# A change to a kernel

A Trainium2 kernel in raw Bass. Each change is traced through the code before it is run; then its result is given, and at the end why.

## The inputs

The reference program's inputs, by name, type and shape:

~~~text
x: float32 [128, 64, 128]
ctx_1024: float32 [128, 64, 128]
L0_attn_Wq: float32 [128, 1024]
L0_attn_bq: float32 [1024]
L0_attn_Wk: float32 [128, 1024]
L0_attn_bk: float32 [1024]
L0_attn_Wv: float32 [128, 1024]
L0_attn_bv: float32 [1024]
L0_attn_Wproj: float32 [1024, 128]
L0_attn_bproj: float32 [128]
L0_attn_wq_feat: float32 [64, 32]
L0_attn_wk_feat: float32 [64, 32]
L0_xattn_Wq: float32 [128, 128]
L0_xattn_bq: float32 [128]
L0_xattn_Wk: float32 [128, 128]
L0_xattn_bk: float32 [128]
L0_xattn_Wv: float32 [128, 128]
L0_xattn_bv: float32 [128]
L0_xattn_Wo: float32 [128, 128]
L0_xattn_bo: float32 [128]
L0_ffn_W_fc: float32 [512, 128]
L0_ffn_ln_w: float32 [512]
L0_ffn_ln_b: float32 [512]
L0_ffn_W_proj: float32 [128, 512]
~~~

## The kernel

This version passes the check below. Parts that the changes do not touch are left out, as marked.

~~~python
import numpy as np
import concourse.bass as bass
from concourse import mybir
from contextlib import ExitStack
NB = 128
T = 64
D = 128
# ... lines 8 to 14 stand in the diff
    def wait_ge(self, sem, value):
# ... lines 16 to 42 stand in the diff
flip3@1 up0@1 up1@1 up2@1 up3@1 st3@2 stat@1 turn0+@1 ap3@2 turn1+@1 turn2+@1 turn3+@1 down0@1 down1@1 down2@1 down3@1 st3@1 ap3@1
"""
def step(word):
    word, _, lag = word.partition("@")
    on_act, word = word.endswith("+"), word.rstrip("+")
    name = word if word in WHOLE else word.rstrip("0123456789")
    return name, int(word[len(name):] or 0), int(lag or 0), on_act
def plan():
    at = []
    for name, t, n, on_act in map(step, HEAD.split()):
        at.append((name, n, t, on_act))
    for n in range(1, NG - 1):
        for name, t, lag, on_act in map(step, PERIOD.split()):
            if 0 <= n - lag < NG:
                at.append((name, n - lag, t, on_act))
    for name, t, n, on_act in map(step, TAIL.split()):
        at.append((name, NG - n, t, on_act))
    return at
def decoder_kernel(nc, a, out):
# ... lines 62 to 65 left out
    two = range(2)
    with ExitStack() as ctx:
        def sb(name, cols, dt=F32, parts=128):
            return ctx.enter_context(nc.sbuf_tensor(name, [parts, cols], dt))
        def sem(name):
            return ctx.enter_context(nc.semaphore("s_" + name))
        PLAN = plan()
        flipped = {s for name, s, t, _ in PLAN if name == "flip"}
        by_pe = sorted({s for name, s, t, _ in PLAN if name == "turn"})
        split = {s for name, s, t, _ in PLAN if name == "cs"}
        bank = [ctx.enter_context(nc.psum_tensor(f"bank{i}", [128, 512], F32)) for i in range(8)]
        full = [sem(f"bank{i}_full") for i in range(8)]
        empty = [sem(f"bank{i}_empty") for i in range(8)]
        uses = {}
# ... lines 80 to 82 left out
        def filled(name, s, t=0):
            b, n = uses[name, s, t]
            return full[b], n
        def emptied(name, s, t=0):
            b, n = uses[name, s, t]
            return empty[b], n
        pack, PT, kp = sb("pack", 4096), [sb(f"PT{i}", 2048) for i in two], sb("kp", 2048)
# ... lines 90 to 96 left out
        bvblk, nb, sel = PT[0][:, 0:1024], PT[0][:, 1024:1152], PT[0][:, 1152:1280]
        bpj, bo = row1[0:1, 0:128], row1[0:1, 128:256]
        fq, fk, bqT, bkT, ind = [small1[:, SMALL1[i]:SMALL1[i + 1]] for i in range(5)]
        ident, lnw, xWq, xWk, xWv, xWo, xbv, xbq, xbk, jm, bm, spr = [small2[:, SMALL2[i]:SMALL2[i + 1]] for i in range(12)]
        xWall = small2[:, SMALL2[2]:SMALL2[6]]
        ones16 = PT[1][:, 512:640].bitcast(F16)
        ones, mhalf = PT[1][:, 512:640], sb("mhalf", 4)
        Mh, Ml = sb("Mh", 2048, F16), sb("Ml", 2048, F16)
        Wqf, Wkf = [(sb(f"W{k}fh", 512, F16), sb(f"W{k}fl", 512, F16)) for k in "qk"]
        qb = sb("qb", 4)
        nbeta, biasA, bias2, bias3 = sb("nbeta", 128), sb("biasA", 128), sb("bias2", 128), sb("bias3", 128)
        tfc, tpj = sb("tfc", 512, F16), sb("tpj", 512, F16)
        Sneg, nr = small1[:, 0:128], sb("nr", 4)
# ... lines 110 to 116 stand in the diff
        xWh, xWl = sb("xWh", 512, F16), sb("xWl", 512, F16)
        xWqh, xWkh, xWvh, xWoh = [xWh[:, 128 * i:128 * i + 128] for i in range(4)]
        xWql, xWkl, xWvl, xWol = [xWl[:, 128 * i:128 * i + 128] for i in range(4)]
        cxs = sb("cxs", 1024, F16)
        Vblk, OT = [sb(f"Vblk{i}", 2048) for i in two], [sb(f"OT{i}", 512) for i in two]
        Qh, Ql, Kh, Kl = [sb(n, 512, F16) for n in ("Qh", "Ql", "Kh", "Kl")]
        mx, Mrow = [sb(f"mx{i}", 64) for i in two], [sb(f"Mrow{i}", 128, F16, 64) for i in two]
        rs, cn, cT = [sb(f"rs{i}", 32) for i in two], [sb(f"cn{i}", 256) for i in two], [sb(f"cT{i}", 256) for i in two]
        cs = [sb(f"cs{i}", 512, F16) for i in two]
# ... lines 126 to 131 left out
        st, mv, ve, rstd = [{k: sb(n + k, c) for k in "1234"} for n, c in (("st", 24), ("mv", 8), ("ve", 4), ("rstd", 4))]
        V3 = [v[:, :].rearrange("p (n c) -> p n c", c=32) for v in Vblk]
        s_small1, s_WkT, s_WqT, s_Wvp, s_small2, s_Wff, s_bv = [sem(n + "_loaded") for n in ("small1", "WkT", "WqT", "Wvp", "small2", "Wff", "bv")]
        s_xT, s_sel = sem("xT_loaded"), sem("sel")
        s_xs, s_cx = [sem(f"xs{i}_loaded") for i in two], sem("cxT_loaded")
        s_mrow = [sem(f"M{i}_spread") for i in two]
        s_y = [sem(f"y{i}_stored") for i in two]
        s_const, s_zero = sem("constants"), sem("zeros")
        s_hi = {k: sem(k + "_hi") for k in ("wq", "wk")}
# ... lines 141 to 147 stand in the diff
        s_qp, s_kp = [sem(f"Q{i}_packed") for i in two], [sem(f"K{i}_packed") for i in two]
        s_nr, s_ms, s_x2c = sem("mean_rstd"), sem("mean_part"), sem("x2_less_mean")
        s_ch, s_cl, s_cn, s_cT = sem("c_hi"), sem("c_lo"), sem("c_normal"), sem("c_turned")
        s_xwh, s_xwl = sem("xW_hi"), sem("xW_lo")
        s_cxh, s_cxl = sem("ctx_hi"), sem("ctx_lo")
        s_x1h, s_x1l, s_x1T = sem("x1_hi"), sem("x1_lo"), sem("x1_transposed")
        s_x2h, s_x2l, s_x2T = sem("x2_hi"), sem("x2_lo"), sem("x2_transposed")
        s_x2hp, s_tpw, s_ly = sem("x2_hi_by_pe"), sem("W_proj_scaled"), sem("last_y")
        s_gs, s_gh, s_gl, s_gT = sem("g_scaled"), sem("g_hi"), sem("g_lo"), [sem(f"g{t}_transposed") for t in range(4)]
# ... lines 157 to 164 stand in the diff
            w = Passed(e)
            fills = dict(FILL)
            def start(name, s, t=0):
                b, n = uses[name, s, t]
                if n > 1:
                    w.wait_ge(empty[b], n - 1)
                for _ in range(fills.pop((name, s, t), 0)):
                    if s == 0:
                        w.wait_ge(s_const, 1)
                        e.matmul(bank[b][:, 0:256], ones16[:, 0:128], ones16, start=True, stop=True)
                    else:
                        e.matmul(bank[b][:, :], tpj[:, 0:128], tfc[:, :], start=True, stop=True)
                return bank[b], full[b]
# ... lines 178 to 192 left out
            def mh(c2):
# ... lines 194 to 196 left out
                for k in range(4):
                    for c in range(2 * c2, 2 * c2 + 2):
                        r = slice(64 * (c % 2), 64 * (c % 2) + 64)
                        i = 4 * c2 + k
                        m = e.matmul(bank[uses["mh", 0, c][0]][:, tile(k)], WvT[r, tile(i)], Wpj[r, tile(i)], start=True, stop=True)
                        if k == 3:
                            m.then_inc(filled("mh", 0, c)[0], 1)
            def acc(name, lhs, rhs, row, n):
# ... lines 205 to 210 left out
                if name == "biasA":
                    w.wait_ge(s_sel, 1)
                    w.wait_ge(*emptied("nbeta", 0))
                elif name == "nbeta":
                    w.wait_ge(s_Wvp, 16)
                elif name == "bias2":
                    w.wait_ge(s_small2, 16)
# ... lines 218 to 222 left out
            def gam():
                bk, done = start("gam", 0)
                w.wait_ge(s_rows, 4)
                e.matmul(bk[:, 0:2], ones[:, :], colsum[:, :], start=True, stop=True).then_inc(done, 1)
            def sbar():
# ... lines 228 to 232 left out
            def kexp(s, t):
                bk, done = start("k", s, t)
                w.wait_ge(s_xl, s + 1)
                w.wait_ge(*emptied("wk", 0))
# ... lines 237 to 239 left out
            def qexp(s, g_):
                bk, done = start("q", s, g_)
                w.wait_ge(s_xl, s + 1)
                w.wait_ge(*emptied("wq", 0))
                e.matmul(bk[:, :], Wqf[0][:, tile(g_)], xh[s % 2][:, :], start=True, stop=False)
                e.matmul(bk[:, :], Wqf[0][:, tile(g_)], xl[s % 2][:, :], start=False, stop=False)
                e.matmul(bk[:, :], Wqf[1][:, tile(g_)], xh[s % 2][:, :], start=False, stop=True).then_inc(done, 1)
            def ksum(s):
                bk, done = start("ks", s)
# ... lines 249 to 278 stand in the diff
                w.wait_ge(s_xs[s % 2], 16 * (s // 2 + 1))
                w.wait_ge(*emptied("k", s, t))
                e.matmul(bk[:, :], xs[s % 2][r0:r0 + 64, tile(t)], kp[r0:r0 + 64, tile(t, 512)], start=True, stop=True).then_inc(done, 1)
            def cmat(s, b):
                bk, done = start("c", s, b)
                if s == 0 and b == 0:
                    for i in range(4):
                        w.wait_ge(*emptied("mh", 0, i))
                w.wait_ge(*emptied("g", s, b))
                for g_ in range(4):
                    for G, M in ((Gh, Mh), (Gl, Mh), (Gh, Ml)):
                        for j in range(4):
# ... lines 291 to 313 stand in the diff
                    w.wait_ge(s_ln["1"], 4 * s + t + 1)
                    m = e.transpose(bk[:, tile(t)], x1[s % 2][:, tile(t)], ident[:, :])
                m.then_inc(done, 1)
            def kproj(s):
                bk, done = start("kproj", s)
# ... lines 319 to 323 left out
            def qproj(s):
                bk, done = start("qproj", s)
                if s in flipped:
                    w.wait_ge(*emptied("flip", s))
# ... lines 328 to 334 left out
            def vproj(s):
# ... lines 336 to 343 left out
            def score(s, tp):
# ... lines 345 to 350 left out
                for t2 in two:
                    for g_ in range(4):
                        for j in range(4):
                            bk, done = start("score", s, 4 * tp + j)
                            rows = slice(32 * j, 32 * j + 31)
# ... lines 356 to 361 left out
            def rows(s):
                bk, done = start("rows", s)
                for i in range(8):
                    w.wait_ge(*emptied("score", s, i))
                e.transpose(bk[0:64, 0:128], mx[s % 2][:, :], ident[:, :]).then_inc(done, 1)
            def prob(s, tp):
# ... lines 368 to 371 left out
                for t2 in two:
                    for g_ in range(4):
                        for j in range(4):
                            bk, done = start("prob", s, 4 * tp + j)
                            rows = slice(32 * j, 32 * j + 32)
# ... lines 377 to 382 left out
            def pv(s, tp):
# ... lines 384 to 388 left out
                for t2 in two:
                    for hh in range(H):
                        g_, j = hh // 4, hh % 4
                        c0 = 512 * j + 256 * t2 + 64 * g_
# ... lines 393 to 395 left out
            def proj(s, tp):
# ... lines 397 to 409 left out
            def flip3(s):
# ... lines 411 to 416 left out
            def up(s, t):
                bk, done = start("up", s, t)
                w.wait_ge(s_prep, 5)
                if s in by_pe:
                    w.wait_ge(*emptied("flip3", s, t // 2))
# ... lines 422 to 425 left out
            def turn(s, t):
                bk, done = start("turn", s, t)
                w.wait_ge(*emptied("up", s, t))
# ... lines 429 to 431 left out
            def down(s, t):
                bk, done = start("down", s, t)
                if s in by_pe:
                    w.wait_ge(s_tpw, 1)
                    w.wait_ge(*emptied("turn", s, t))
# ... lines 437 to 444 left out
            for name, s, t, on_act in PLAN:
# ... lines 446 to 453 left out
                elif name == "biasA":
                    acc("biasA", sel, nb, bpj, 1)
                elif name == "bias2":
                    acc("bias2", xbv, xWo, bo, 1)
                elif name == "nbeta":
                    acc("nbeta", bvblk, Wpj, None, 8)
                elif name == "gam":
                    gam()
                elif name == "bias3":
# ... lines 463 to 472 stand in the diff
            def copy(name, s, t, dst, parts=128, cols=512, scale=1.0, shape=None):
                bk = bank[uses[name, s, t][0]][0:parts, 0:cols]
                w.wait_ge(*filled(name, s, t))
                src = bk if shape is None else bk.rearrange(shape, k=4)
                e.activation(dst, src, ACT.Copy, scale=scale).then_inc(emptied(name, s, t)[0], 1)
            def hi(name, dst):
                w.wait_ge(*filled(name, 0))
                e.activation(dst[:, :], bank[uses[name, 0, 0][0]][:, :], ACT.Copy).then_inc(s_hi[name], 1)
            def mh(c2):
                for c in range(2 * c2, 2 * c2 + 2):
                    o = Mh[:, :].rearrange("p (c k a n) -> p c k a n", c=2, k=4, a=2)[:, c // 2, :, c % 2, :]
                    w.wait_ge(*filled("mh", 0, c))
                    e.activation(o, bank[uses["mh", 0, c][0]][:, :].rearrange("p (k n) -> p k n", k=4), ACT.Copy, scale=1 / GS).then_inc(s_mhh, 1)
            def nbeta_():
                w.wait_ge(*filled("nbeta", 0))
                e.activation(nb, bank[uses["nbeta", 0, 0][0]][:, 0:128], ACT.Copy)
                copy("nbeta", 0, 0, nbeta[:, :], cols=128, scale=-1e-6)
            def kexp(s, t):
# ... lines 491 to 493 left out
                e.activation(kp[:, tile(t, 512)], bank[uses["k", s, t][0]][:, :], ACT.Exp).then_inc(emptied("k", s, t)[0], 1)
            def qexp(s, g_):
                w.wait_ge(*filled("q", s, g_))
                w.wait_ge(*emptied("wb", 0))
# ... lines 498 to 507 stand in the diff
                elif s > 0:
                    w.wait_ge(*filled("c", s - 1, b + 4))
                w.wait_ge(*filled("g", s, b))
                e.activation(Gh[b % 4][:, :], bank[uses["g", s, b][0]][:, :], ACT.Copy, scale=GS).then_inc(s_gth, 1)
            def cmat(s, b):
                if s > 0:
                    w.wait_ge(*filled("o", s - 1, b // 2))
                copy("c", s, b, Cb[b][:, :])
            def xw():
                w.wait_ge(s_small2, 16)
                e.activation(xWh[:, :], xWall, ACT.Copy).then_inc(s_xwh, 1)
            def x1hi(s):
# ... lines 520 to 522 left out
                e.activation(x1s[:, 0:512], x1[s % 2][:, :], ACT.Copy).then_inc(s_x1h, 1)
            def flip(s):
                if s > 0:
                    w.wait_ge(*filled("qproj", s - 1))
                copy("flip", s, 0, x1T[:, :])
            def kproj(s):
                w.wait_ge(s_small2, 16)
                if s > 0:
                    w.wait_ge(s_kp[(s - 1) % 2], 48 * ((s - 1) // 2 + 1))
                w.wait_ge(*filled("kproj", s))
                e.activation(Kh[:, :], bank[uses["kproj", s, 0][0]][:, :], ACT.Identity, bias=xbk[:, 0:1]).then_inc(s_kh, 1)
            def qproj(s):
                w.wait_ge(s_small2, 16)
                if s > 0:
                    w.wait_ge(s_qp[(s - 1) % 2], 48 * ((s - 1) // 2 + 1))
                w.wait_ge(*filled("qproj", s))
                e.activation(Qh[:, :], bank[uses["qproj", s, 0][0]][:, :], ACT.Identity, bias=xbq[:, 0:1]).then_inc(s_qh, 1)
            def vproj(s):
                p = s % 2
                w.wait_ge(s_zero, ZEROS)
                if s > 1:
                    w.wait_ge(*filled("pv", s - 2, 1))
                w.wait_ge(*filled("vproj", s))
                b3 = bank[uses["vproj", s, 0][0]][:, :].rearrange("p (n c) -> p n c", c=8)
                e.activation(V3[p][0:64, :, 0:8], b3[0:64], ACT.Copy)
                e.activation(V3[p][64:128, :, 9:17], b3[64:128], ACT.Copy).then_inc(emptied("vproj", s)[0], 1)
            def rows(s):
# ... lines 550 to 552 left out
            def prob(s, tp):
                w.wait_ge(*filled("prob", s, 4 * tp))
                if s > 0:
                    w.wait_ge(*filled("pv", s - 1, tp))
                else:
                    w.wait_ge(*emptied("biasA", 0))
                    w.wait_ge(*emptied("bias2", 0))
                    w.wait_ge(*emptied("nbeta", 0))
# ... lines 561 to 563 left out
                    e.activation(PT[tp][:, tile(j, 512)], bank[uses["prob", s, i][0]][:, :], ACT.Exp, scale=SM).then_inc(emptied("prob", s, i)[0], 1)
            def chi(s, tp):
                w.wait_ge(s_cT, 2 * s + tp + 1)
                if s > 0:
                    w.wait_ge(*filled("proj", s - 1, tp))
                e.activation(cs[tp][:, 0:256], cT[tp][:, :], ACT.Copy).then_inc(s_ch, 1)
            def flip3(s):
                if s > 0:
                    w.wait_ge(*filled("up", s - 1, 3))
                for h in two:
                    w.wait_ge(*filled("flip3", s, h))
                    e.activation(x2T[:, tile(h, 256)], bank[uses["flip3", s, h][0]][:, 0:256], ACT.Copy).then_inc(s_x2hp, 1)
            def up(s, t):
                w.wait_ge(*filled("up", s, t))
                if s == 0:
                    w.wait_ge(*emptied("bias3", 0))
                    w.wait_ge(*emptied("sbar", 0))
                elif s - 1 in by_pe:
                    w.wait_ge(*filled("turn", s - 1, t))
                else:
                    w.wait_ge(s_gl, 4 * s - 3 + t)
                e.activation(g[t][:, :], bank[uses["up", s, t][0]][:, :], ACT.Gelu).then_inc(emptied("up", s, t)[0], 1)
            def turn(s, t):
                if s > 0:
                    w.wait_ge(*filled("down", s - 1, t))
# ... lines 589 to 596 left out
            for name, s, t, on_act in PLAN:
# ... lines 598 to 609 left out
                elif name in ("biasA", "bias2", "bias3"):
                    copy(name, 0, 0, {"biasA": biasA, "bias2": bias2, "bias3": bias3}[name][:, :], cols=128)
                elif name == "sbar":
                    for k in ("wq", "wk", "wb"):
                        w.wait_ge(*emptied(k, 0))
                    copy("sbar", 0, 0, Sneg, cols=128, scale=-1.0)
                elif name == "nbeta":
                    nbeta_()
                elif name in ("kproj", "qproj", "vproj", "rows", "flip3"):
# ... lines 619 to 626 stand in the diff
            w = Passed(e)
            def constants_():
                e.memset(ones[:, :], 1.0).then_inc(s_const, 1)
                e.memset(mhalf[:, :], -0.5).then_inc(s_const, 1)
                e.memset(KSz[:, :], 0.0).then_inc(s_const, 1)
            def lo(name, dst):
                w.wait_ge(s_hi[name], 1)
                e.tensor_tensor(dst[1][:, :], bank[uses[name, 0, 0][0]][:, :], dst[0][:, :], ALU.subtract).then_inc(emptied(name, 0)[0], 1)
            def xw():
                w.wait_ge(s_xwh, 1)
                w.wait_ge(s_small2, 16)
                e.tensor_tensor(xWl[:, :], xWall, xWh[:, :], ALU.subtract).then_inc(s_xwl, 1)
            def mh(c2):
                for c in range(2 * c2, 2 * c2 + 2):
                    hi, lo_ = [v[:, :].rearrange("p (c k a n) -> p c k a n", c=2, k=4, a=2)[:, c // 2, :, c % 2, :] for v in (Mh, Ml)]
                    w.wait_ge(s_mhh, c + 1)
                    e.scalar_tensor_tensor(lo_, bank[uses["mh", 0, c][0]][:, :].rearrange("p (k n) -> p k n", k=4), 1 / GS, hi,
                                           ALU.mult, ALU.subtract).then_inc(emptied("mh", 0, c)[0], 1)
# ... lines 645 to 651 stand in the diff
            def gam():
                bk = bank[uses["gam", 0, 0][0]]
                w.wait_ge(s_Wff, 32)
                w.wait_ge(s_small2, 16)
                for n, W in enumerate((Wfc, Wpr)):
                    e.tensor_reduce(colsum[:, n:n + 1], W[:, :], AX.X, ALU.add, apply_absolute_value=True).then_inc(s_rows, 2)
                w.wait_ge(*filled("gam", 0))
                e.tensor_scalar(hg[:, 0:2], bk[:, 0:2], 1.0 / 65536, 1e-6, ALU.mult, ALU.add).then_inc(emptied("gam", 0)[0], 1)
                w.wait_ge(*emptied("gam", 0))
                e.tensor_scalar(hg[:, 2:4], hg[:, 0:2], -0.5, None, ALU.mult).then_inc(s_prep, 1)
                w.wait_ge(s_prep, 1)
                e.tensor_scalar(hg[:, 0:2], hg[:, 0:2], 0.5, None, ALU.mult).then_inc(s_rows, 1)
# ... lines 664 to 667 left out
                    e.scalar_tensor_tensor(dst[:, :], W[:, :], hg[:, n:n + 1], tmp[:, :], ALU.is_gt, ALU.subtract).then_inc(s_rows, 1)
                w.wait_ge(s_rows, 7)
                e.tensor_copy(tpj[:, :], tpr[:, :]).then_inc(s_prep, 1)
                for c in range(4):
# ... lines 672 to 681 stand in the diff
                w.wait_ge(*filled("flip", s))
                e.tensor_copy(x1T[:, :], bank[uses["flip", s, 0][0]][:, :]).then_inc(emptied("flip", s)[0], 1)
# ... lines 684 to 701 stand in the diff
                w.wait_ge(*filled("dT", s))
                e.tensor_scalar(De[:, :], bank[uses["dT", s, 0][0]][:, 0:64], 1e-6, None, ALU.add).then_inc(emptied("dT", s)[0], 1)
                w.wait_ge(*emptied("dT", s))
# ... lines 705 to 715 stand in the diff
                                       ALU.mult, ALU.subtract).then_inc(emptied("g", s, b)[0], 1)
            def cmat(s, b):
                if s > 0:
# ... lines 719 to 731 stand in the diff
                        continue
                    w.wait_ge(*emptied(ready, s, t // 2 if ready == "proj" else t))
                    e.bn_stats(st[k][:, 6 * t:6 * t + 6], x[t]).then_inc(s_st[k], 1)
                w.wait_ge(s_st[k], 4 * s + 4)
# ... lines 736 to 742 left out
            def apply(k, s, x):
                w.wait_ge(s_rstd[k], s + 1)
                for t in range(4):
                    e.tensor_scalar(x[:, tile(t)], x[:, tile(t)], mv[k][:, 2 * t:2 * t + 1], rstd[k][:, t:t + 1], ALU.subtract, ALU.mult).then_inc(s_ln[k], 1)
            def qproj(s):
                w.wait_ge(s_qh, s + 1)
                e.scalar_tensor_tensor(Ql[:, :], bank[uses["qproj", s, 0][0]][:, :], xbq[:, 0:1], Qh[:, :],
                                       ALU.add, ALU.subtract).then_inc(emptied("qproj", s)[0], 1)
            def kproj(s):
                w.wait_ge(s_kh, s + 1)
                e.scalar_tensor_tensor(Kl[:, :], bank[uses["kproj", s, 0][0]][:, :], xbk[:, 0:1], Kh[:, :],
                                       ALU.add, ALU.subtract).then_inc(emptied("kproj", s)[0], 1)
            def score(s, tp):
                if s > 1:
                    w.wait_ge(*filled("rows", s - 2))
                for j in range(4):
                    i = 4 * tp + j
                    to = mx[s % 2][:, :].rearrange("p (a j g c) -> p a j g c", a=2, j=4, g=4)[:, :, j, :, tp]
                    w.wait_ge(*filled("score", s, i))
                    e.tensor_reduce(to, bank[uses["score", s, i][0]][:, :].rearrange("p (a g k) -> p a g k", a=2, g=4), AX.X, ALU.max).then_inc(emptied("score", s, i)[0], 1)
            def oturn(s, tp):
# ... lines 764 to 766 left out
                w.wait_ge(*emptied("pv", s, tp))
                e.reciprocal(r3, b3[:, :, 8:18:9]).then_inc(s_rs, 1)
                w.wait_ge(s_rs, n)
                own = b3[:, :, 0:18].rearrange("p m (b c) -> p m b c", b=2)[:, :, :, 0:8]
                e.tensor_tensor(cn[tp][:, :].rearrange("p (b m c) -> p m b c", b=2, m=16), own, r3.unsqueeze(3).to_broadcast([128, 16, 2, 8]), ALU.mult).then_inc(s_cn, 1)
                w.wait_ge(s_cn, n)
                if s > 0 and s - 1 not in split:
                    w.wait_ge(*filled("proj", s - 1, tp))
# ... lines 775 to 777 left out
            def proj(s, tp):
                p = s % 2
                w.wait_ge(s_x1b, s + 1)
                if s > 1:
                    w.wait_ge(*emptied("down", s - 2, 3))
                w.wait_ge(*filled("proj", s, tp))
                e.tensor_tensor(x2[p][:, tile(tp, 256)], bank[uses["proj", s, tp][0]][:, 0:256], x1[s % 2][:, tile(tp, 256)], ALU.add).then_inc(emptied("proj", s, tp)[0], 1)
            def flip3(s):
# ... lines 786 to 789 left out
                    e.tensor_tensor(x2T[:, tile(2 + h, 256)], bank[uses["flip3", s, h][0]][:, 0:256], x2T[:, tile(h, 256)],
                                    ALU.subtract).then_inc(emptied("flip3", s, h)[0], 1)
            def stat(s):
# ... lines 793 to 795 left out
            def turn(s, t):
# ... lines 797 to 799 left out
                e.tensor_copy(gT32[t][:, :], bank[uses["turn", s, t][0]][:, :]).then_inc(emptied("turn", s, t)[0], 1)
            def last_down(s, t):
# ... lines 802 to 809 left out
                w.wait_ge(*emptied("down", s, t))
                e.scalar_tensor_tensor(y, y, rstd["4"][:, t:t + 1], x2[s % 2][:, tile(t)], ALU.mult, ALU.add).then_inc(s_ly, 1)
                w.wait_ge(s_ly, t + 1)
                e.bn_stats(st["3"][:, 6 * t:6 * t + 6], y).then_inc(s_st["3"], 1)
            def down(s, t):
# ... lines 815 to 822 left out
                w.wait_ge(*filled("down", s, t))
                e.scalar_tensor_tensor(yo[p][:, tile(t)], bank[uses["down", s, t][0]][:, 0:128], rstd["4"][:, t:t + 1], x2[p][:, tile(t)],
                                       ALU.mult, ALU.add).then_inc(emptied("down", s, t)[0], 1)
            constants_()
            for name, s, t, on_act in PLAN:
# ... lines 828 to 849 left out
                elif name == "qproj":
                    qproj(s)
                elif name == "kproj":
                    kproj(s)
                elif name in ("st1", "st2", "st3"):
                    x, ready = {"st1": (x1, "o"), "st2": (x2, "proj"), "st3": (yo, "down")}[name]
                    stats(name[2], s, [x[s % 2][:, tile(i)] for i in range(4)], ready)
                elif name in ("ap1", "ap2", "ap3"):
                    apply(name[2], s, {"ap1": x1, "ap2": x2, "ap3": yo}[name][s % 2])
                elif name == "flip3":
# ... lines 860 to 869 stand in the diff
                for i in two:
                    n = 3 * i
                    w.wait_ge(s_zero, n)
                    e.memset(Vblk[i][:, :], 0.0).then_inc(s_zero, 1)
                    w.wait_ge(s_zero, n + 1)
                    e.memset(V3[i][0:64, :, 8:9], 1.0).then_inc(s_zero, 1)
                    w.wait_ge(s_zero, n + 2)
                    e.memset(V3[i][64:128, :, 17:18], 1.0).then_inc(s_zero, 1)
                w.wait_ge(s_zero, 6)
            def split(s):
                p = s % 2
                w.wait_ge(s_xT, 16 * (s + 1))
                if s > 1:
                    w.wait_ge(*filled("q", s - 2, 3))
                e.tensor_copy(xh[p][:, :], xT[:, :]).then_inc(s_xh, 1)
                w.wait_ge(s_xh, s + 1)
                e.tensor_tensor(xl[p][:, :], xT[:, :], xh[p][:, :], ALU.subtract).then_inc(s_xl, 1)
            def csplit(s):
                w.wait_ge(s_cx, 16 * (s + 1))
                if s > 0:
                    w.wait_ge(*filled("kproj", s - 1))
                    w.wait_ge(*filled("vproj", s - 1))
# ... lines 892 to 894 left out
            def addbias(dst, src, bias):
                return e.tensor_tensor(dst[:, :].rearrange("p (t d) -> p t d", t=4), src[:, :].rearrange("p (t d) -> p t d", t=4),
                                       bias[:, :].unsqueeze(1).to_broadcast([128, 4, 128]), ALU.add)
            def xbias(s):
                w.wait_ge(s_xs[s % 2], 16 * (s // 2 + 1))
                w.wait_ge(*emptied("biasA", 0))
                if s > 0:
                    w.wait_ge(*emptied("o", s - 1, 3))
                addbias(xb, xs[s % 2], biasA).then_inc(s_xb, 1)
            def denom(s):
                w.wait_ge(s_small2, 16)
# ... lines 906 to 913 stand in the diff
                w.wait_ge(s_ve[k], s + 1)
                w.wait_ge(s_const, 2)
                e.tensor_tensor(rstd[k][:, :], ve[k][:, :], mhalf[:, :], ALU.pow).then_inc(s_rstd[k], 1)
# ... lines 917 to 920 left out
            def x1lo(s):
                w.wait_ge(s_ln["1"], 4 * s + 4)
                w.wait_ge(s_x1h, s + 1)
                e.tensor_tensor(x1s[:, 512:1024], x1[s % 2][:, :], x1s[:, 0:512], ALU.subtract).then_inc(s_x1l, 1)
            def ab1(s):
                w.wait_ge(s_ln["1"], 4 * s + 4)
                w.wait_ge(*emptied("bias2", 0))
                if s in flipped:
                    w.wait_ge(*filled("flip", s))
                else:
                    w.wait_ge(s_x1l, s + 1)
                addbias(x1[s % 2], x1[s % 2], bias2).then_inc(s_x1b, 1)
            def ap2(s):
# ... lines 934 to 940 left out
            def ab2(s):
                if s in by_pe:
                    w.wait_ge(*filled("flip3", s, 1))
# ... lines 944 to 946 left out
                w.wait_ge(*emptied("bias3", 0))
                addbias(x2[s % 2], x2[s % 2], bias3).then_inc(s_x2b, 1)
            def gscale(s, t):
                w.wait_ge(s_Wff, 32)
                w.wait_ge(s_st["4"], 4 * s + t + 1)
                e.tensor_tensor(g[t][:, :], g[t][:, :], lnr[:, :], ALU.mult).then_inc(s_gs, 1)
# ... lines 953 to 956 left out
            def stat(s):
                if s > 0:
                    w.wait_ge(*emptied("down", s - 1, 3))
# ... lines 960 to 963 left out
                e.tensor_tensor(nr[:, :], mv["4"][:, 0::2], rstd["4"][:, :], ALU.mult).then_inc(s_nr, 1)
# ... lines 965 to 992 left out
        def sp_program(e):
# ... lines 994 to 1011 left out
            def loadx(s):
# ... lines 1013 to 1020 left out
            def loadc(s):
# ... lines 1022 to 1033 left out
            def spread(dst, r, src, done):
# ... lines 1035 to 1044 left out
            def kpack(s):
# ... lines 1046 to 1053 left out
            def rows(s):
# ... lines 1055 to 1068 left out
            def ap2(s):
                w.wait_ge(s_x2l, s + 1)
                if s > 0:
                    w.wait_ge(*filled("up", s - 1, 3))
                e.dma_start(x2T[:, :].rearrange("p (n c) -> p n c", n=8), x2s[:, :], transpose=True).then_inc(s_x2T, 16)
            def glo(s, t):
                w.wait_ge(s_gl, 4 * s + t + 1)
                if s > 0:
                    w.wait_ge(*filled("down", s - 1, t))
                e.dma_start(gT[t][:, :].rearrange("p (n c) -> p n c", n=8), gs[t % 2][:, :], transpose=True).then_inc(s_gT[t], 16)
            def ap3(s):
# ... lines 1080 to 1119 left out
def constants():
    f = np.float32
    p = np.arange(128)
    c = {}
# ... lines 1124 to 1131 stand in the diff
    import concourse.bacc as bacc
    from concourse.bass_utils import run_bass_kernel_spmd as run
    w = {k: np.asarray(v) for k, v in inputs.items()}
    f = np.float32
# ... lines 1136 to 1144 left out
    for k in "qk":
        feat[k] = np.zeros((128, 64), f)
        feat[k][0:64, 0:32] = feat[k][64:128, 32:64] = w[f"L0_attn_w{k}_feat"]
    A["small1"] = np.concatenate([feat["q"], feat["k"], *[w[f"L0_attn_b{k}"].reshape(8, 128).T for k in "qk"], c["ind"]], axis=1)
# ... lines 1149 to 1158 stand in the diff
    xb = [w[f"L0_xattn_b{k}"].reshape(4, 4, 8).transpose(1, 2, 0).reshape(128, 1) for k in "qk"]
    Wo, xbv = [v.reshape(4, 4, 8, -1).transpose(1, 0, 2, 3).reshape(128, -1) for v in (w["L0_xattn_Wo"].T, w["L0_xattn_bv"])]
    A["small2"] = np.concatenate([
        c["ident"], w["L0_ffn_ln_w"].reshape(4, 128).T, *xW, w["L0_xattn_Wv"].T, Wo, np.repeat(xbv, 128, axis=1), *xb,
        c["jm"], c["bm"], c["spread"]], axis=1)
    A["Wff"] = np.concatenate([w["L0_ffn_W_fc"].T, w["L0_ffn_W_proj"].T.reshape(4, 128, 128).transpose(1, 0, 2).reshape(128, 512),
                               np.repeat(w["L0_ffn_ln_b"].reshape(4, 128).T[:, :, None], 128, axis=2).reshape(128, 512)], axis=1)
    A["rest"] = np.stack([np.zeros_like(c["shift"]), c["shift"]])
# ... lines 1167 to 1178 left out
~~~

## The check

Each version is built for the chip and then run in the instruction-level simulator with its race detector on. The run must end, and the outputs must be finite and agree with the reference within bounds. A version can fail by a data race, a semaphore race, a deadlock, NaN or inf, wrong values, a read of memory that it has not written, or a refusal by the build. The simulator fills memory that was never written with NaN and refuses most reads of bytes that still belong to an earlier tile.

## Change 1, to the kernel above

~~~diff
--- before.py
+++ after.py
@@ -8,7 +8,7 @@
 NG = 16
 H = 16
 SMALL1 = (0, 64, 128, 136, 144, 176)
-SMALL2 = (0, 128, 132, 260, 388, 516, 644, 772, 773, 774, 778, 786, 914)
+SMALL2 = (0, 128, 132, 260, 388, 516, 644, 772, 773, 774, 778, 781, 1293)
 class Passed:
     def __init__(self, e):
         self.e, self.value = e, {}
@@ -16,27 +16,25 @@
         if self.value.get(sem.name, 0) < value:
             self.e.wait_ge(sem, value)
             self.value[sem.name] = value
-WIDE = {"score": 4, "prob": 4, "flip3": 2, "mh": 2}
-BANKED = "k q ks kst dT bc g c o flip kproj vproj qproj score rows prob pv proj flip3 up turn down wq wk wb mh biasA bias2 nbeta gam bias3 sbar".split()
+WIDE = {"score": 4, "prob": 4, "bc": 4, "o": 4, "flip3": 2, "mh": 2}
+BANKED = "k q ks dT bc g c o flip kproj vproj qproj score rows prob pv proj flip3 up turn down wq wk wb mh biasA bias2 nbeta gam bias3 sbar".split()
 FILL = {("wk", 0, 0): 25, ("rows", 15, 0): 2}
 WHOLE = "small1 small2 x1s flip3 ab1 ab2 st1 st2 st3 ap1 ap2 ap3 bias2 bias3".split()
 HEAD = """
 wk wb wq k0@0 small1 k1@0 zeros WkT k2@0 WqT split@0 k3@0 q0@0 q1@0 ks@0 g0+@0 g1+@0 loadx@0 mh0 mh1 Wvp g2+@0 g3+@0 bv q2@0 small2 kst@0 Wff nbeta
-q3@0 gam biasA g4+@0 g5@0 split@1 xb@0 loadc@0 g6@0 g7@0 c0+@0 dT@0 c1+@0 loadx@1 loadx@2 c2+@0 c3@0 xw c4@0 c5+@0 c6@0 c7+@0 bias2 bc0@0 bc1@0 bc2@0
-bc3@0 csplit@0 bias3 sbar
+q3@0 gam biasA g4+@0 g5@0 split@1 xb@0 loadc@0 g6@0 g7@0 c0+@0 dT@0 c1+@0 loadx@1 loadx@2 c2+@0 c3@0 xw c4@0 c5+@0 c6@0 c7+@0 bias2 bc@0 csplit@0 bias3 sbar
 """
 PERIOD = """
-k0 k1 down0@4 down1@4 k2 score0@2 split@-1 loadc score1@2 o0@1 o1@1 o2@1 o3@1 rows@2 st1@1 g0+ g1+ g2+ g3 ap2@3 down2@4 k3 down3@4 ab2@3 q0 prob0@2
+k0 k1 down0@4 down1@4 k2 score0@2 split@-1 loadc score1@2 o@1 rows@2 st1@1 g0+ g1+ g2+ g3 ap2@3 down2@4 k3 down3@4 ab2@3 q0 prob0@2
 prob1@2 st3@4 ap1@1 ap3@4 c0+ c1 pv0@2 x1s@1 ab1@1 ks gs0@3 c2 gs1@3 pv1@2 stat@3 up0@3 up1@3 up2@3 up3@3 q1 gh0@3 oturn0@2 cs0@2 kst q2 cs1@2
 oturn1@2 q3 g4 g5 g6 gs2@3 gl0@3 g7 gh1@3 qproj@1 gl1@3 kproj@1 c3 qpack@1 dT c4+ kpack@1 c5 c6 gs3@3 c7+ proj0@2 csplit proj1@2 vproj@1 xb gh2@3
-st2@2 gl2@3 bc0 loadx@-2 gl3@3 gh3@3 bc1 bc2 bc3
-"""
+st2@2 gl2@3 bc loadx@-2 gl3@3 gh3@3 """
 TAIL = """
-k0@1 k1@1 loadc@1 score0@3 o0@2 ap2@4 score1@3 ab2@4 kproj@2 o1@2 o2@2 o3@2 kpack@2 st1@2 rows@3 g0@1 g1@1 gs0@4 ap1@2 k2@1 down0@5 down1@5 up0@4 tw@1
-up1@4 x1s@2 gs1@4 down2@5 down3@5 stat@4 gl0@4 up2@4 up3@4 prob0@3 c0@1 c1@1 xb@1 k3@1 g2@1 g3@1 gs2@4 gl1@4 prob1@3 c2@1 gh0@4 pv0@3 qproj@2 ks+@1
+k0@1 k1@1 loadc@1 score0@3 o@2 ap2@4 score1@3 ab2@4 kproj@2 kpack@2 st1@2 rows@3 g0@1 g1@1 gs0@4 ap1@2 k2@1 down0@5 down1@5 up0@4 tw@1
+up1@4 x1s@2 gs1@4 down2@5 down3@5 stat@4 gl0@4 up2@4 up3@4 prob0@3 c0@1 c1@1 xb@1 k3@1 g2@1 g3@1 gs2@4 gl1@4 prob1@3 c2@1 gh0@4 pv0@3 qproj@2 ks@1
 pv1@3 gh1@4 qpack@2 vproj@2 q0@1 cs0@3 oturn0@3 cs1@3 oturn1@3 gs3@4 score0@2 csplit@1 c3@1 gh2@4 gh3@4 score1@2 gl2@4 gl3@4 q1@1 q2@1 down0@4 kst@1
 proj0@3 q3@1 ab1@2 down1@4 proj1@3 rows@2 g4+@1 st2@3 st3@5 g5@1 g6+@1 g7+@1 ap2@3 kproj@1 c4@1 dT@1 c5+@1 kpack@1 ab2@3 c6@1 down2@4 down3@4 gs0@3
-prob0@2 bc0@1 gs1@3 bc1@1 bc2@1 bc3@1 c7@1 up0@3 stat@3 ap3@5 up1@3 up2@3 up3@3 o0@1 o1@1 prob1@2 o2@1 gh0@3 o3@1 st1@1 st3@4 ap1@1 pv0@2 pv1@2
+prob0@2 bc@1 gs1@3 c7@1 up0@3 stat@3 ap3@5 up1@3 up2@3 up3@3 o@1 prob1@2 gh0@3 st1@1 st3@4 ap1@1 pv0@2 pv1@2
 oturn0@2 gh1@3 flip+@1 qproj@1 gh2@3 score0@1 vproj@1 qpack@1 gl0@3 gs2@3 gl1@3 score1@1 gh3@3 gl2@3 gs3@3 down0@3 oturn1@2 ab1@1 down1@3
 down2@3 gl3@3 rows@1 proj0@2 proj1@2 st2@2 down3@3 prob0@1 ap3@4 ab2@2 prob1@1 st3@3 ap2@2 pv0@1 flip3@2 pv1@1 oturn0@1 up0@2 oturn1@1 up1@2
  up2@2 up3@2 turn0+@2 stat@2 ap3@3 proj0@1 turn1+@2 proj1@1 st2@1 ab2@1 turn2@2 turn3+@2 down0@2 down1@2 ap2@1 down2@2 down3@2
@@ -110,7 +108,7 @@
         colsum, hg = PT[1][:, 256:258], PT[1][:, 258:262]
         xh, xl = [sb(f"xh{i}", 512, F16) for i in two], [sb(f"xl{i}", 512, F16) for i in two]
         qT, xb = sb("qT", 2048), sb("xb", 512)
-        KS, KSz, De, Dv, Dblk = sb("KS", 512), sb("KSz", 1056), sb("De", 64), sb("Dv", 64), sb("Dblk", 512)
+        KS, KSz, De, Dv, Dblk = sb("KS", 512), sb("KSz", 1056), sb("De", 64), sb("Dv", 64), sb("Dblk", 128)
         Gh, Gl, Cb = [sb(f"Gh{i}", 512, F16) for i in range(4)], [sb(f"Gl{i}", 512, F16) for i in range(4)], [sb(f"Cb{i}", 512) for i in range(8)]
         x1, x1T = [sb(f"x1{i}", 512) for i in two], sb("x1T", 512)
         x1s, x1h = sb("x1s", 1024, F16), x1T[:, :].bitcast(F16)
@@ -141,7 +139,7 @@
         s_mhh, s_gth = sem("Mh_hi"), sem("G_hi")
         s_rows, s_prep = sem("prep_rows"), sem("prep_ternary")
         s_xh, s_xl = sem("xh"), sem("xl")
-        s_De, s_Dv, s_Dblk, s_xb = sem("D_eps"), sem("Dv"), sem("Dblk"), sem("xb")
+        s_kown, s_Dv, s_Dblk, s_xb = sem("K_sums_placed"), sem("Dv"), sem("Dblk"), sem("xb")
         s_x1b, s_x2b = sem("x1_biased"), sem("x2_biased")
         s_qh, s_kh, s_rs = sem("Q_hi"), sem("K_hi"), sem("rs")
         s_rest = sem("rest_rows_loaded")
@@ -157,8 +155,7 @@
         by_head = "p (g n) -> p g n"
         s_st, s_mv, s_ve, s_rstd, s_ln = [{k: sem(f"ln{k}_{n}") for k in "1234"} for n in ("stats", "mean", "var_eps", "rstd", "done")]
         ZEROS = 6
-        K4 = KSz[:, 0:1024].rearrange("p (b g c) -> p b g c", b=8, g=4)
-        Kown = KSz[:, :].rearrange("p (b r) -> p b r", b=8)[:, :, 0:128].rearrange("p b (g c) -> p g b c", g=4)[:, :, :, 0:4]
+        Kown = KSz[:, :].rearrange("p (u r) -> p u r", u=8)[:, :, 0:128].rearrange("p u (t c) -> p u t c", t=4)[:, :, :, 0:4]
         def tile(t, w=128):
             return slice(t * w, t * w + w)
         def pe_program(e):
@@ -249,30 +246,33 @@
                 for t in range(4):
                     w.wait_ge(*emptied("k", s, t))
                 for t in range(4):
-                    m = e.matmul(bk[32 * t:32 * t + 32, :], ind[:, :], kp[:, tile(t, 512)], start=True, stop=True)
-                m.then_inc(done, 1)
-            def ksum_turn(s):
-                bk, done = start("kst", s)
-                w.wait_ge(s_small2, 16)
-                w.wait_ge(*emptied("ks", s))
-                for g_ in range(4):
-                    m = e.transpose(bk[:, tile(g_)], KS[:, tile(g_)], ident[:, :])
+                    by_col = kp[:, tile(t, 512)].rearrange("p (g j f) -> p g j f", g=4, j=4)
+                    for j in range(4):
+                        m = e.matmul(bk[32 * j:32 * j + 32, tile(t)], ind[:, :], by_col[:, :, j, :], start=True, stop=True)
                 m.then_inc(done, 1)
             def denom(s):
                 bk, done = start("dT", s)
-                w.wait_ge(*emptied("kst", s))
+                w.wait_ge(s_kown, s + 1)
                 for g_ in range(4):
                     w.wait_ge(*emptied("q", s, g_))
-                for b in range(8):
-                    for g_ in range(4):
-                        m = e.matmul(bk[32 * g_:32 * g_ + 32, 0:64], K4[:, b, g_, :], qT[:, g_ * 512 + b * 64:g_ * 512 + b * 64 + 64],
-                                     start=(b == 0), stop=(b == 7))
-                m.then_inc(done, 1)
-            def broadcast(s, g_):
-                bk, done = start("bc", s, g_)
+                for u in range(8):
+                    c, g_ = u // 4, u % 4
+                    for t in range(4):
+                        m = e.matmul(bk[32 * t:32 * t + 32, 0:64], KSz[:, tile(4 * u + t, 32)], qT[:, tile(8 * g_ + 2 * t + c, 64)],
+                                     start=(u == 0), stop=(u == 7))
+                m.then_inc(done, 1)
+            def broadcast(s):
+                for g_ in range(4):
+                    start("bc", s, g_)
                 w.wait_ge(s_small2, 16)
                 w.wait_ge(s_Dblk, s + 1)
-                e.matmul(bk[:, :], spr[32 * g_:32 * g_ + 32, :], Dblk[32 * g_:32 * g_ + 32, :], start=True, stop=True).then_inc(done, 1)
+                for r in range(4):
+                    for t in range(4):
+                        g_ = (t + r) % 4
+                        rows = slice(32 * t, 32 * t + 32)
+                        m = e.matmul(bank[uses["bc", s, g_][0]][:, tile(t)], spr[rows, tile(g_)], Dblk[rows, :], start=True, stop=True)
+                        if r == 3:
+                            m.then_inc(filled("bc", s, g_)[0], 1)
             def gmat(s, b):
                 t, r0 = b // 2, 64 * (b % 2)
                 bk, done = start("g", s, b)
@@ -291,23 +291,26 @@
                             hh = 4 * g_ + j
                             m = e.matmul(bk[32 * j:32 * j + 32, tile(g_)], G[b % 4][:, tile(hh, 32)], M[:, tile(hh)], start=(G is Gh and M is Mh), stop=(M is Ml))
                 m.then_inc(done, 1)
-            def outp(s, t):
-                bk, done = start("o", s, t)
+            def outp(s):
+                for t in range(4):
+                    start("o", s, t)
                 w.wait_ge(s_Dblk, s + 1)
                 if s == 0:
                     w.wait_ge(*emptied("nbeta", 0))
+                for t in range(4):
+                    rows = slice(32 * t, 32 * t + 32)
+                    e.matmul(bank[uses["o", s, t][0]][:, 0:128], Dblk[rows, :], nbeta[rows, :], start=True, stop=False)
                 for g_ in range(4):
                     w.wait_ge(*emptied("bc", s, g_))
-                w.wait_ge(*emptied("c", s, 2 * t))
-                w.wait_ge(*emptied("c", s, 2 * t + 1))
-                for bb in range(2):
-                    e.matmul(bk[64 * bb:64 * bb + 64, 0:128], Dblk[:, tile(2 * t + bb, 64)], nbeta[:, :], start=True, stop=False)
-                for g_ in range(4):
-                    for bb in range(2):
-                        b = 2 * t + bb
-                        m = e.matmul(bk[64 * bb:64 * bb + 64, 0:128], qT[:, g_ * 512 + b * 64:g_ * 512 + b * 64 + 64],
-                                     Cb[b][:, tile(g_)], start=False, stop=(g_ == 3))
-                m.then_inc(done, 1)
+                for t in range(4):
+                    bk, done = bank[uses["o", s, t][0]], filled("o", s, t)[0]
+                    w.wait_ge(*emptied("c", s, 2 * t))
+                    w.wait_ge(*emptied("c", s, 2 * t + 1))
+                    for g_ in range(4):
+                        for bb in two:
+                            b = 2 * t + bb
+                            m = e.matmul(bk[64 * bb:64 * bb + 64, 0:128], qT[:, tile(8 * g_ + b, 64)], Cb[b][:, tile(g_)], start=False, stop=(g_ == 3))
+                    m.then_inc(done, 1)
             def flip(s):
                 bk, done = start("flip", s)
                 for t in range(4):
@@ -463,10 +466,10 @@
                     acc("bias3", lnb, tpr, None, 4)
                 elif name == "sbar":
                     sbar()
-                elif name in ("ks", "kst", "dT", "flip", "kproj", "qproj", "vproj", "rows", "flip3"):
-                    {"ks": ksum, "kst": ksum_turn, "dT": denom, "flip": flip, "kproj": kproj, "qproj": qproj, "vproj": vproj, "rows": rows, "flip3": flip3}[name](s)
+                elif name in ("ks", "dT", "bc", "o", "flip", "kproj", "qproj", "vproj", "rows", "flip3"):
+                    {"ks": ksum, "dT": denom, "bc": broadcast, "o": outp, "flip": flip, "kproj": kproj, "qproj": qproj, "vproj": vproj, "rows": rows, "flip3": flip3}[name](s)
                 elif name in BANKED:
-                    {"k": kexp, "q": qexp, "bc": broadcast, "g": gmat, "c": cmat, "o": outp, "score": score, "prob": prob, "pv": pv,
+                    {"k": kexp, "q": qexp, "g": gmat, "c": cmat, "score": score, "prob": prob, "pv": pv,
                      "proj": proj, "up": up, "turn": turn, "down": down}[name](s, t)
         def act_program(e):
             w = Passed(e)
@@ -498,10 +501,6 @@
                 if s > 0:
                     w.wait_ge(*filled("o", s - 1, 3))
                 e.activation(qT[:, tile(g_, 512)], bank[uses["q", s, g_][0]][:, :], ACT.Exp, bias=qb[:, g_:g_ + 1]).then_inc(emptied("q", s, g_)[0], 1)
-            def ksum(s):
-                if s > 0:
-                    w.wait_ge(*filled("kst", s - 1))
-                copy("ks", s, 0, KS[:, :])
             def gmat(s, b):
                 if b >= 4:
                     w.wait_ge(*filled("c", s, b - 4))
@@ -619,8 +618,8 @@
                     {"kproj": kproj, "qproj": qproj, "vproj": vproj, "rows": rows, "flip3": flip3}[name](s)
                 elif name in ("k", "q", "g", "prob", "up", "gh"):
                     {"k": kexp, "q": qexp, "g": gmat, "prob": prob, "up": up, "gh": ghi}[name](s, t)
-                elif on_act and name in ("ks", "flip"):
-                    {"ks": ksum, "flip": flip}[name](s)
+                elif on_act and name == "flip":
+                    flip(s)
                 elif on_act:
                     {"c": cmat, "turn": turn}[name](s, t)
         def dve_program(e):
@@ -645,7 +644,7 @@
             def sel_():
                 w.wait_ge(s_const, 1)
                 w.wait_ge(s_small2, 16)
-                e.tensor_scalar(sel, ones[:, :], bm[:, 0:1], None, ALU.mult).then_inc(s_sel, 1)
+                e.tensor_scalar(sel, ones[:, :], bm[:, 2:3], None, ALU.mult).then_inc(s_sel, 1)
             def bias_cols():
                 w.wait_ge(*filled("wb", 0))
                 e.tensor_copy(qb[:, :], bank[uses["wb", 0, 0][0]][:, 0:4]).then_inc(emptied("wb", 0)[0], 1)
@@ -672,10 +671,8 @@
                     m = e.tensor_scalar(tmp[:, tile(c)], tpr[:, tile(c)], lnw[:, c:c + 1], None, ALU.mult)
                 m.then_inc(s_const, 1)
             def ksum(s):
-                if s > 0:
-                    w.wait_ge(*filled("kst", s - 1))
                 w.wait_ge(*filled("ks", s))
-                e.tensor_copy(KS[:, :], bank[uses["ks", s, 0][0]][:, :]).then_inc(emptied("ks", s)[0], 1)
+                e.transpose(KS[:, :].rearrange("p (c g t) -> p t g c", c=32, g=4), bank[uses["ks", s, 0][0]][:, :]).then_inc(emptied("ks", s)[0], 1)
             def flip(s):
                 if s > 0:
                     w.wait_ge(*filled("qproj", s - 1))
@@ -684,18 +681,15 @@
             def pv(s, tp):
                 w.wait_ge(*filled("pv", s, tp))
                 e.transpose(OT[tp][:, :].rearrange("p (q g m) -> p g q m", q=4, g=4), bank[uses["pv", s, tp][0]][:, :]).then_inc(emptied("pv", s, tp)[0], 1)
-            def ksum_turn(s):
-                bk = bank[uses["kst", s, 0][0]]
+            def ksum_place(s):
                 w.wait_ge(s_const, 3)
                 w.wait_ge(s_small2, 16)
                 if s > 0:
                     w.wait_ge(*filled("dT", s - 1))
-                w.wait_ge(*filled("kst", s))
-                for t in range(4):
-                    src = bk[:, :].rearrange("p (g c) -> p g c", g=4)[:, :, 32 * t:32 * t + 2].unsqueeze(3).to_broadcast([128, 4, 2, 4])
-                    own = jm[:, :].unsqueeze(1).unsqueeze(1).to_broadcast([128, 4, 2, 4])
-                    m = e.tensor_tensor(Kown[:, :, 2 * t:2 * t + 2, :], src, own, ALU.mult)
-                m.then_inc(emptied("kst", s)[0], 1)
+                w.wait_ge(*emptied("ks", s))
+                sums = KS[:, 0:32].rearrange("p (u t) -> p u t", u=8).unsqueeze(3).to_broadcast([128, 8, 4, 4])
+                own = jm[:, :].unsqueeze(1).unsqueeze(1).to_broadcast([128, 8, 4, 4])
+                e.tensor_tensor(Kown, sums, own, ALU.mult).then_inc(s_kown, 1)
             def denom(s):
                 if s > 0:
                     w.wait_ge(s_Dv, s)
@@ -705,11 +699,12 @@
                 if s > 0:
                     w.wait_ge(s_Dblk, s)
                 e.reciprocal(Dv[:, :], De[:, :]).then_inc(s_Dv, 1)
-            def broadcast(s, g_):
-                v = qT[:, tile(g_, 512)]
-                w.wait_ge(*emptied("q", s, g_))
-                w.wait_ge(*filled("bc", s, g_))
-                e.tensor_tensor(v, v, bank[uses["bc", s, g_][0]][:, :], ALU.mult).then_inc(emptied("bc", s, g_)[0], 1)
+            def broadcast(s):
+                for g_ in range(4):
+                    v = qT[:, tile(g_, 512)]
+                    w.wait_ge(*emptied("q", s, g_))
+                    w.wait_ge(*filled("bc", s, g_))
+                    e.tensor_tensor(v, v, bank[uses["bc", s, g_][0]][:, :], ALU.mult).then_inc(emptied("bc", s, g_)[0], 1)
             def gmat(s, b):
                 w.wait_ge(s_gth, 8 * s + b + 1)
                 e.scalar_tensor_tensor(Gl[b % 4][:, :], bank[uses["g", s, b][0]][:, :], GS, Gh[b % 4][:, :],
@@ -719,13 +714,14 @@
                     w.wait_ge(*filled("o", s - 1, b // 2))
                 w.wait_ge(*filled("c", s, b))
                 e.tensor_copy(Cb[b][:, :], bank[uses["c", s, b][0]][:, :]).then_inc(emptied("c", s, b)[0], 1)
-            def outp(s, t):
+            def outp(s):
                 p = s % 2
                 w.wait_ge(s_xb, s + 1)
                 if s > 1:
                     w.wait_ge(*emptied("proj", s - 2, 1))
-                w.wait_ge(*filled("o", s, t))
-                e.tensor_tensor(x1[p][:, tile(t)], bank[uses["o", s, t][0]][:, 0:128], xb[:, tile(t)], ALU.add).then_inc(emptied("o", s, t)[0], 1)
+                for t in range(4):
+                    w.wait_ge(*filled("o", s, t))
+                    e.tensor_tensor(x1[p][:, tile(t)], bank[uses["o", s, t][0]][:, 0:128], xb[:, tile(t)], ALU.add).then_inc(emptied("o", s, t)[0], 1)
             def stats(k, s, x, ready):
                 for t in range(4):
                     if k == "3" and s == NG - 1:
@@ -860,10 +856,10 @@
                     flip3(s)
                 elif name == "stat":
                     stat(s)
-                elif name in ("kst", "dT"):
-                    {"kst": ksum_turn, "dT": denom}[name](s)
-                elif name in ("bc", "o", "score", "oturn", "proj", "down"):
-                    {"bc": broadcast, "o": outp, "score": score, "oturn": oturn, "proj": proj, "down": down}[name](s, t)
+                elif name in ("kst", "dT", "bc", "o"):
+                    {"kst": ksum_place, "dT": denom, "bc": broadcast, "o": outp}[name](s)
+                elif name in ("score", "oturn", "proj", "down"):
+                    {"score": score, "oturn": oturn, "proj": proj, "down": down}[name](s, t)
         def pool_program(e):
             w = Passed(e)
             def zeros():
@@ -906,8 +902,8 @@
                 w.wait_ge(s_Dv, s + 1)
                 if s > 0:
                     w.wait_ge(*filled("o", s - 1, 3))
-                e.tensor_tensor(Dblk[:, :].rearrange("p (b n) -> p b n", b=8), Dv[:, :].unsqueeze(1).to_broadcast([128, 8, 64]),
-                                bm[:, :].unsqueeze(2).to_broadcast([128, 8, 64]), ALU.mult).then_inc(s_Dblk, 1)
+                e.tensor_tensor(Dblk[:, :].rearrange("p (c n) -> p c n", c=2), Dv[:, :].unsqueeze(1).to_broadcast([128, 2, 64]),
+                                bm[:, 0:2].unsqueeze(2).to_broadcast([128, 2, 64]), ALU.mult).then_inc(s_Dblk, 1)
             def root(k, s):
                 w.wait_ge(s_mv[k], 4 * s + 4)
                 e.tensor_scalar(ve[k][:, :], mv[k][:, 1::2], 1e-5, 1.0, ALU.add, ALU.mult).then_inc(s_ve[k], 1)
@@ -1124,8 +1120,8 @@
     c["ident"] = np.eye(128, dtype=f)
     c["ind"] = (p[:, None] // 64 == np.arange(32)[None, :]).astype(f)
     c["jm"] = (p[:, None] // 32 == np.arange(4)[None, :]).astype(f)
-    c["bm"] = (p[:, None] % 32 // 4 == np.arange(8)[None, :]).astype(f)
-    c["spread"] = (p[:, None] % 4 == p[None, :] // 32).astype(f)
+    c["bm"] = np.stack([p % 32 < 16, p % 32 >= 16, p < 16], axis=1).astype(f)
+    c["spread"] = (p[:, None] % 16 == np.arange(512)[None, :] // 32).astype(f)
     c["shift"] = np.where(np.arange(32)[:, None] % 8 == 7, np.float16(128), np.float16(0)).repeat(2048, axis=1)
     return c
 def kernel(**inputs):
@@ -1149,10 +1145,10 @@
     A["WqT"], A["WkT"] = WT["q"], WT["k"]
     A["Wvp"] = np.concatenate([WT["v"], pairs(w["L0_attn_Wproj"])], axis=1)
     bv = w["L0_attn_bv"].reshape(8, 2, 64)
-    blk = np.zeros((2, 64, 8, 4, 8, 4), f)
+    blk = np.zeros((2, 64, 8, 8, 16), f)
     for i in range(8):
         for hp in range(2):
-            blk[hp, :, i, i // 2, :, 2 * (i % 2) + hp] = bv[i, hp][:, None]
+            blk[hp, :, i, :, 2 * i + hp] = bv[i, hp][:, None]
     A["bvblk"] = blk.reshape(128, 1024)
     A["row1"] = np.concatenate([w["L0_attn_bproj"], w["L0_xattn_bo"]])[None, :]
     xW = [w[f"L0_xattn_W{k}"].T.reshape(128, 4, 4, 8).transpose(0, 2, 3, 1).reshape(128, 128) for k in "qk"]
~~~

### Trace

1. Hunks in order.
- SMALL2: bm becomes 3 columns (778:781), spr 512 columns (781:1293).
- WIDE gains bc and o at 4. BANKED loses kst. The plan strings turn bc0..3 and o0..3 into bc and o, and `ks+@1` becomes `ks@1`.
- Dblk goes from 512 to 128 columns; semaphore s_De becomes s_kown; K4 goes; Kown gets a new view.
- PE: ksum writes 16 blocks, ksum_turn goes, and denom, broadcast and outp are rewritten. Dispatch follows.
- ACT: ksum removed.
- DVE: sel reads bm column 2; ksum becomes a 32x32 transpose; ksum_place replaces ksum_turn; broadcast and outp loop inside.
- Pool: Dblk built with 2 blocks.
- Host: bm, spread and bvblk.

2. Space and widths. small2 grows 379 columns (1516 bytes) if its hidden allocation follows SMALL2; Dblk shrinks 384 columns (1536 bytes). Net is minus 20 bytes. The host concatenation gives jm 4, bm 3 (`np.stack` of three, axis 1) and spread 512, so 774+4+3+512 = 1293, equal to the constant.

3. PE ksum. `by_col[:, :, j, :]` is [128,4,32] with g step 128 and f step 1; the output `bk[32 * j:32 * j + 32, tile(t)]` is 32x128, so 128 elements on each side. Result: bank[32j+c, 128t+32g+f] = half-c sum for head 4g+j; ind columns 2..31 are zero, so rows c>=2 are written zeros. Every call has start=True and stop=True, and no block is written twice, so clearing bits over bank x quadrant j loses no sum. All 128x512 elements are written. The output starts at 0/32/64/96.

4. DVE ksum. Does the strided transpose land correctly? Block (t,g) gives out[32j+f, t, g, c] at column 16c+4g+t. It has three free dims, as pv's output has, and a PSUM fp32 source as pv has; the stride of 16 is new, but each element is a whole fp32 word in SBUF. `KS[:, 0:32]` holds c = 0,1, and (u t) reads u = 4c+g. That agrees with `c, g_ = u // 4, u % 4`.

5. Kown. Its address is 132u+32t+k = 32(4u+t)+(4u+k). For u=0: block t, columns 0..3; u=3: 12..15; u=7: 28..31. The largest is 924+96+3 = 1023, inside 1056. Blocks never spill, and the other columns keep the memset zero, since the same addresses are rewritten each step. The read-after-write on KS is closed by `w.wait_ge(*emptied("ks", s))`, and the memset by s_const 3.

6. Removed waits. ksum no longer waits for filled kst(s-1). Could KS be overwritten while ksum_place(s-1) reads it? ksum(s) waits for filled ks(s). PE issues ks(s) after dT(s-1) in the plan, and dT(s-1) waited s_kown >= s, which ksum_place(s-1) raises on completion. In the head, dT@0 precedes the first period's ks; in a middle period dT(n-1) precedes ks(n); in the tail dT(14) precedes ks@1. Ordered. KSz is guarded by `filled("dT", s - 1)`.

7. PE denom. For u=0..7 and t=0..3 the output is quadrant t, columns 0:64, with start only at u=0. Four groups are open in one bank but in different quadrants, which the Trainium skill's PSUM page calls independent. `tile(8 * g_ + 2 * t + c, 64)` is 512g+64b with b = 2t+c. Row 32t+4u+k = 32t+16c+4g+k, so all 32 rows of each quadrant accumulate 8 products. De then reads only written data.

8. Dblk and broadcast. Column 64c+n equals Dv where (p%32>=16)==c. spread has p%16 == (128g+m)//32 = 4g+m//32. So bank g, column 128t+64c+n, receives Dv[32t+16c+4g+j]: exactly qT's group g, batch 2t+c. Each bank gets tiles t=0..3 once. The increment at r=3 occurs once per bank, on its last matmul: g=3 at t=0, g=0 at t=1, g=1 at t=2, g=2 at t=3. Four increments for four WIDE uses.

9. Row tiles in broadcast. Sequence (t,g): (0,0)(1,1)(2,2)(3,3)(0,1)(1,2)(2,3)(3,0). Bank 1 is written by row tile 1, then, three matmuls later, by row tile 0. The Trainium skill's PSUM page says two TensorE writes from different row tiles into one bank x quadrant at once collide. Row tile 0 is free once (0,0) ends, about 4 ns before (1,1) ends, so a short overlap on silicon is not excluded by a printed line. The tensor engine page keeps matmul starts and ends in program order, so values and the final increment are ordered. Whether the simulator's detector treats this PE pair as unordered is not printed. This stays open as the main risk.

10. PE outp. First matmul: Dblk[32t.., 128] with nbeta[32t..] into bank t, start=True, covering 128 partitions and 128 columns. Later matmuls have start=False, four groups into each 64-row half, so the bits are set. Each row tile has its own bank here, and the later K=128 matmuls share rows with it. Sum over p%32 = 16c+4g+j needs nbeta row = head p%16. Host: `blk[hp, :, i, :, 2 * i + hp]` puts head 2i+hp at column 16x+head; total 2*64*8*8*16 = 131072 = 128*1024. Correct.

11. biasA: sel selects p<16, so it sums rows 0..15 of nb, all sixteen heads once. Correct.

12. Reuse. Dblk(s) waits for filled o(s-1,3), which follows all Dblk reads. qT waits for the same. Cb[b] waits for filled o(s-1,b//2), raised after that t's reads. The xb and x1 waits stay as before.

13. Bank deadlock. Lines 80 to 82 are left out; the score and flip3 keys suggest index width*t+i over eight banks in turn. Head: q3 would take mh's first bank, emptied by DVE earlier in the plan. Period: o takes score0's four banks, whose reductions precede o on DVE. Tail: o@2 takes bc2, bc3, k0, k1; bc@1 takes c5, c6, down2, down3; o@1 takes bc1..3 and c7; prob1@2 takes up0..3. Every occupant has its consumer earlier in the plan, and no consumer waits on PE work later than the item that takes its bank. PE skips kst, as it is no longer in BANKED; DVE keeps it under `("kst", "dT", "bc", "o")`. DVE ksum's dispatch line is left out; no plan item now carries `ks+`, so the lost ACT branch is unused.

14. Unseen remainder: hidden uses of s_De, bm, spr or Dblk, and Pool/SP dispatch on bc or o, cannot be judged. The printed lines use each new name after its definition.

15. Weighing. Index algebra, counts and reuse waits all close. The riskiest new access is the broadcast write by row tile 0 into a bank row tile 1 has just written; in-order matmul completion with the increment `if r == 3` closes it for data, though a bank conflict remains conceivable. Second is the strided DVE transpose, closed by the matching order (t,g,c). The forecast is a pass, with a PE bank conflict as the leading alternative.

Verdict before the run: it passes the check (chance of passing: 76 in 100).

### Result

The version failed with a data race.

~~~text
PsumBankConflict: PSUM bank conflict (core 0): PE WRITE(bank6) and the earlier PE WRITE(bank6) both use PSUM bank 6, partitions 0-31, and nothing orders them: the earlier instruction is PE instruction #540 and engine PE is only synchronized with PE instructions through #392. PSUM collision: two Tensor Engine matmuls from different row tiles (stationary operands at SBUF partitions 32 and 0, tiling mode 32x128) write the same PSUM bank quadrant (partitions 0-127 and 0-127) without ordering. The PE array runs different row tiles of one tiling mode concurrently; on trn2 this is NRT error 1004 (PSUM_COLLISION) at 4 or more fp32 columns per matmul and silently wrong sums at 1-2 columns.
Prior Instruction I-7014 :  PE Matmult out=[dt.float32@bank6_set+128:[[512, 128], [1, 128]]] in=[dt.float32@Dblk_set+4096:[[128, 32], [1, 128]], dt.float32@small2_set+42285:[[1293, 32], [1, 128]]] start_tensor_calc=True stop_tensor_calc=True tile_size=(32, 128) tile_position=(32, 0) 
Current Instruction I-7017 :  PE Matmult out=[dt.float32@bank6_set:[[512, 128], [1, 128]]] in=[dt.float32@Dblk_set:[[128, 32], [1, 128]], dt.float32@small2_set+909:[[1293, 32], [1, 128]]] start_tensor_calc=True stop_tensor_calc=True tile_size=(32, 128) tile_position=(0, 0) 
~~~

## Trying a fix

Step 9 left this open. I-7014 is (t, g_) = (1, 1), stationary at partition 32; I-7017 is (0, 1) at partition 0, both in bank6. A repair can order the row tiles or give each its own bank; exchanging t and g_ does the latter without waits.

~~~diff
--- before.py
+++ after.py
@@ -271,7 +271,7 @@
                         g_ = (t + r) % 4
                         rows = slice(32 * t, 32 * t + 32)
-                        m = e.matmul(bank[uses["bc", s, g_][0]][:, tile(t)], spr[rows, tile(g_)], Dblk[rows, :], start=True, stop=True)
+                        m = e.matmul(bank[uses["bc", s, t][0]][:, tile(g_)], spr[rows, tile(g_)], Dblk[rows, :], start=True, stop=True)
                         if r == 3:
-                            m.then_inc(filled("bc", s, g_)[0], 1)
+                            m.then_inc(filled("bc", s, t)[0], 1)
             def gmat(s, b):
                 t, r0 = b // 2, 64 * (b % 2)
@@ -702,8 +702,9 @@
             def broadcast(s):
                 for g_ in range(4):
-                    v = qT[:, tile(g_, 512)]
                     w.wait_ge(*emptied("q", s, g_))
-                    w.wait_ge(*filled("bc", s, g_))
-                    e.tensor_tensor(v, v, bank[uses["bc", s, g_][0]][:, :], ALU.mult).then_inc(emptied("bc", s, g_)[0], 1)
+                for t in range(4):
+                    v = qT[:, :].rearrange(by_head, g=4)[:, :, tile(t)]
+                    w.wait_ge(*filled("bc", s, t))
+                    e.tensor_tensor(v, v, bank[uses["bc", s, t][0]][:, :].rearrange(by_head, g=4), ALU.mult).then_inc(emptied("bc", s, t)[0], 1)
             def gmat(s, b):
                 w.wait_ge(s_gth, 8 * s + b + 1)
~~~

Bank t now holds four groups of 128 columns, all from row tile t, and VectorE multiplies the matching columns 512g_ + 128t of qT. Each bank still gets one full and one empty increment, and all four q waits precede the writes. The remaining risk is outp, where a 32-row matmul and 128-row matmuls share a bank; their tiling modes differ, while the message concerns one mode. A fault in the unrun remainder could also show. Chance of passing: 79 in 100.

The patched version passed the check.

The run confirms the exchange of t and g_: each `bc` bank is now written from one row tile, so the conflict is cured, though the patched version was not run on a chip. No wait was added on PE. VectorE's four q waits cost no order, since `denom` on PE already waits for all four before Dblk can exist. `outp`, left as it was, passed with its mixed matmul heights. No part of the change is given up.

## Why change 1 failed

The deciding rule is in the message and on the Trainium skill's PSUM page: different row tiles may not write one bank × quadrant at once, and software must order them; disjoint columns do not help. Before the change each `bc` bank took a single matmul, from `spr[32 * g_:32 * g_ + 32, :]`, so no pair existed. A chip is exposed too: that page measured error 1004 from four fp32 columns, though whether this rotation overlaps was not run.

The trace in hindsight. Step 9 reached the exact pair, quoted the rule, and stopped at "This stays open as the main risk". It treated safety as a matter of how far apart the two matmuls are, and called the overlap short. The spacing of about 4 ns is a measurement of matmul starts and not an order, and the rule asks for synchronization.

Step 15 then leaned on "in-order matmul completion with the increment `if r == 3`". In-order completion lets one increment stand for all four writes. It does not keep two row tiles from being in the array together. Step 9 had already drawn the same false conclusion with "so values and the final increment are ordered": the increment is ordered, but the order of starts and ends does not protect the values when two row tiles collide. The printed loop has no wait between its matmuls, which was enough to forecast the failure.

Step 10 made the right comparison for `outp`, one bank per row tile, but did not turn it against `broadcast`. The second-ranked risk, the strided DVE transpose, stands unchanged in the patched version, so it was no fault in the check.

To carry over. When a change splits K<128 matmuls over row tiles, list for each PSUM bank × quadrant the start partitions of the operands of the matmuls that write it; two different ones of one tiling mode, with neither a wait that covers the earlier matmul's completion nor an explicit drain before the later, are a conflict, whatever the columns, the spacing or the completion order.
